# A change to a kernel

A Trainium2 kernel in raw Bass. Each change is traced through the code before it is run; then its result is given, and at the end why.

## The inputs

From the reference program:

~~~python
kernel_name = 'mk_sandwich_d2_jaxref_r8_2873a3'
~~~

The reference program's inputs, by name, type and shape:

~~~text
L0_attn_X: float32 [8, 256, 128]
L0_attn_Wq: float32 [128, 1024]
L0_attn_Wk: float32 [128, 256]
L0_attn_Wv: float32 [128, 256]
L0_attn_Wpost: float32 [1024, 128]
L0_ffn_router_w: float32 [128, 16]
L0_ffn_router_b: float32 [16]
L0_ffn_w1: float32 [16, 128, 256]
L0_ffn_b1: float32 [16, 256]
L0_ffn_w2: float32 [16, 256, 128]
L0_ffn_b2: float32 [16, 128]
L1_attn_ln_w: float32 [4, 128]
L1_attn_ln_b: float32 [4, 128]
L1_attn_in_w: float32 [4, 128, 644]
L1_attn_conv_w: float32 [4, 4, 384]
L1_attn_conv_b: float32 [4, 384]
L1_attn_dt_bias: float32 [4, 4]
L1_attn_A_log: float32 [4, 4]
L1_attn_Dp: float32 [4, 4]
L1_attn_norm_w: float32 [4, 256]
L1_attn_out_w: float32 [4, 256, 128]
L1_ffn_g1: float32 [128]
L1_ffn_be1: float32 [128]
L1_ffn_mix_w: float32 [128, 128]
L1_ffn_mix_b: float32 [128]
L1_ffn_g2: float32 [128]
L1_ffn_be2: float32 [128]
L1_ffn_router_w: float32 [128, 8]
L1_ffn_w1: float32 [8, 128, 512]
L1_ffn_b1: float32 [8, 512]
L1_ffn_w2: float32 [8, 512, 128]
L1_ffn_b2: float32 [8, 128]
~~~

## The kernel

This version passes the check below. Parts that the changes do not touch are left out, as marked.

~~~python
from contextlib import ExitStack
import concourse.bass as bass
from concourse import mybir
F32 = mybir.dt.float32
F32R = mybir.dt.float32r
ALU = mybir.AluOpType
ACT = mybir.ActivationFunctionType
AX = mybir.AxisListType
P = 128
EPS = 1e-5
def wait(eng, sem, value):
    if isinstance(value, int) and value <= 0:
        return
    eng.wait_ge(sem, value)
# ... lines 15 to 19 left out
def chain(eng, sem, start=0):
    count = [start]
    def link(ins):
        count[0] += 1
        ins.then_inc(sem, 1)
        eng.wait_ge(sem, count[0])
    link.count = count
    return link
# ... lines 28 to 37 left out
    def sb(self, name, shape, dt=F32):
        return self.tensors.enter_context(self.nc.sbuf_tensor(name, shape, dt))
# ... lines 40 to 44 left out
def layer_norm_stats(v, mem, name, src, ready=lambda t: None):
    bn, merged = mem.sem(name + "_bn"), mem.sem(name + "_merged")
    for half in range(2):
# ... lines 48 to 55 left out
        v.tensor_scalar(mem.var[:, 8 * half:8 * half + 8], mem.mv[:, 8 * half:8 * half + 8, 1], EPS, None,
                        ALU.add).then_inc(mem.var_ready, 1)
def layer_norm_power(g, mem, rstd_ready):
    for half in range(2):
        cols = slice(8 * half, 8 * half + 8)
        g.wait_ge(mem.var_ready, half + 1)
        g.tensor_tensor(mem.rstd[:, cols], mem.var[:, cols], mem.neg_half[:, cols], ALU.pow).then_inc(rstd_ready, 1)
def attention(nc, mem, x_all, w, later_loads):
# ... lines 64 to 76 left out
    S = ps[:, 0:4, :].rearrange("p b (w t) -> p (b w) t", t=256).rearrange("p (s w) t -> p s w t", s=2)
# ... lines 78 to 86 left out
    names = "qk_mm q_sb k_sb s_mm max_ready p_ready t_mm pT_sb o_mm r_ready a_ready aT_mm aT_sb"
    s = {n: mem.sem("a1_" + n) for n in names.split()}
    with nc.Block() as block:
# ... lines 90 to 113 left out
        def _(pe):
# ... lines 115 to 125 left out
            def emit(back, here):
# ... lines 127 to 133 left out
                if back(3):
                    k3, j3, b3 = back(3)
                    pe.wait_ge(s["a_ready"], k3 + 1)
# ... lines 137 to 191 left out
        def _(v):
            def copies(k, j, b):
# ... lines 194 to 198 left out
                if j % 2 == 0:
                    wait(v, s["s_mm"], k - 2)
                    Kh = K[:, (j // 2) % 2, :]
                    v.tensor_scalar(Kh, Kp, E ** -0.5, None, ALU.mult).then_inc(s["k_sb"], 1)
                    v.wait_ge(s["k_sb"], b * (2 * G) + (j // 2 * 2 + 1))
                    v.scalar_tensor_tensor(out=Kl[:, (j // 2) % 2, :], in0=Kp, scalar=E ** -0.5, in1=Kh.bitcast(F32),
                                           op0=ALU.mult, op1=ALU.subtract).then_inc(s["k_sb"], 1)
            def emit(back, here):
# ... lines 207 to 221 left out
                if back(2):
                    k2, j2, b2 = back(2)
                    v.wait_ge(s["p_ready"], k2 + 1)
                    wait(v, s["a_ready"], k2)
# ... lines 226 to 229 left out
                    v.tensor_tensor(At[:, j2 % 2, :].rearrange("p (w e) -> p w e", w=W), O,
                                    rden[:].rearrange("p (w o) -> p w o", o=1).broadcast_to([P, W, E]),
                                    ALU.mult).then_inc(s["a_ready"], 1)
# ... lines 233 to 238 left out
    with nc.Block() as block:
# ... lines 240 to 263 left out
        def _(v):
            for t in range(NT):
                v.tensor_scalar(r_all[:, t, :], x_all[:, t, :], mem.mv[:, t, 0:1], rstd[:, t:t + 1],
                                ALU.subtract, ALU.mult).then_inc(n["n_sb"], 1)
            v.wait_ge(n["n_sb"], NT)
            for c in range(CH):
                v.wait_ge(n["pt_mm"], c + 1)
                tiles = r_all[:, 4 * c:4 * c + 4, :].rearrange("p t d -> p (t d)")
                v.tensor_tensor(tiles, tiles, ps[:, 2 + c % 2, :], ALU.add).then_inc(n["r_sb"], 1)
            v.wait_ge(n["r_sb"], CH)
    add_layer_norm(nc, mem, "a3", r_all, x_all)
def add_layer_norm(nc, mem, name, r_all, x_all):
    rstd_ready, norm_step, x_step = mem.sem(name + "_rstd"), mem.sem(name + "_norm"), mem.sem(name + "_x")
    mem.var_ready = mem.sem(name + "_var")
    def add(eng, q):
        eng.wait_ge(norm_step, 4 * q + 4)
        part = slice(4 * q, 4 * q + 4)
        return eng.tensor_tensor(x_all[:, part, :], x_all[:, part, :], r_all[:, part, :], ALU.add).then_inc(x_step, 1)
    with nc.Block() as block:
        @block.vector
        def _(v):
            layer_norm_stats(v, mem, name, lambda t: r_all[:, t, :])
            for t in range(16):
                v.wait_ge(rstd_ready, t // 8 + 1)
                v.tensor_scalar(r_all[:, t, :], r_all[:, t, :], mem.mv[:, t, 0:1], mem.rstd[:, t:t + 1],
                                ALU.subtract, ALU.mult).then_inc(norm_step, 1)
            for q in (2, 3):
                add(v, q)
            v.wait_ge(x_step, 4)
        @block.gpsimd
        def _(g):
            layer_norm_power(g, mem, rstd_ready)
            for q in (0, 1):
                add(g, q)
            g.wait_ge(x_step, 4)
def normalised_transposes(nc, mem, name, x_all, nT, parts, width, products, weights_in, weights_n, pre=None,
# ... lines 300 to 302 left out
    mem.var_ready = mem.sem(name + "_var_ready")
# ... lines 304 to 310 left out
    def group(g):
        return slice(g * 512, (g + 1) * 512)
    with nc.Block() as block:
        @block.vector
        def _(v):
# ... lines 316 to 324 left out
            for g in range(GROUPS):
                v.wait_ge(rstd_ready, g // 2 + 1)
                wait(v, nT_mm, g - 1)
                for u in range(4):
                    t = 4 * g + u
                    v.tensor_scalar(ntile[:, g % 2, u, :], x_all[:, t, :], mem.mv[:, t, 0:1], mem.rstd[:, t:t + 1],
                                    ALU.subtract, ALU.mult).then_inc(n_ready, 1)
# ... lines 332 to 336 left out
            if add_to is not None:
                for g in range(GROUPS):
                    v.wait_ge(l_mm, g + 1)
                    tiles = add_to[:, 4 * g:4 * g + 4, :].rearrange("p t d -> p (t d)")
                    v.tensor_tensor(tiles, tiles, results[:, group(g)], ALU.add).then_inc(sum_sb, 1)
# ... lines 342 to 346 left out
        def _(pe):
            pe.wait_ge(weights_in, weights_n)
            def product(g):
# ... lines 350 to 352 left out
                for t in range(4 * g, 4 * g + 4):
                    for j, (still, moving) in enumerate(products):
# ... lines 355 to 371 left out
        def _(a):
            def copied(dst, g, done):
                if pre is None:
                    a.copy(dst, ps[:, g % 2, :]).then_inc(done, 1)
                else:
                    a.activation(dst, ps[:, g % 2, :], ACT.Identity, bias=pre[1], scale=pre[0]).then_inc(done, 1)
# ... lines 378 to 390 left out
def route(nc, mem, name, experts, top, normalised, bias, b2, acc):
# ... lines 392 to 405 left out
    with nc.Block() as block:
        @block.vector
        def _(v):
            link = chain(v, mem.sem(name + "_route_step"))
            flat = mem.r_logits[:, 0:N]
            if bias is not None:
                link(v.tensor_tensor(L, tile3(ps[:, 2, :]), bias.rearrange("p (o e) -> p o e", o=1).broadcast_to(
                    [P, NT, experts]), ALU.add))
            else:
                link(v.tensor_copy(flat, ps[:, 2, 0:N]))
# ... lines 416 to 418 left out
            link(v.tensor_tensor(tile3(mem.r_exp), L, best[:, :, 0:1].broadcast_to([P, NT, experts]), ALU.subtract))
            v.sem_inc(centred, 1)
            kth = best[:, :, top - 1:top].broadcast_to([P, NT, experts])
            link(v.tensor_tensor(above, L, kth, ALU.is_gt))
            link(v.tensor_tensor(equal, L, kth, ALU.is_equal))
            link(v.tensor_reduce(small[:, 0, :], above, AX.X, ALU.add))
            link(v.tensor_scalar(small[:, 1, :], small[:, 0, :], -1.0, float(top), ALU.mult, ALU.add))
            link(v.tensor_tensor_scan(mem.r_seen[:, 0:N], mem.keep[experts][:, 0:N], mem.r_equal[:, 0:N], 0.0,
                                      ALU.mult, ALU.add))
            link(v.tensor_tensor(seen, seen, over_experts(small[:, 1, :]), ALU.is_le))
            link(v.tensor_tensor(seen, seen, equal, ALU.mult))
            link(v.tensor_tensor(seen, seen, above, ALU.add))
            v.wait_ge(exp_ready, 1)
            ex = tile3(mem.r_exp)
            link(v.tensor_tensor(gates, ex, seen, ALU.mult))
            link(v.tensor_reduce(small[:, 2, :], gates if normalised else ex, AX.X, ALU.add))
            link(v.reciprocal(small[:, 3, :], small[:, 2, :]))
            v.tensor_tensor(gates, gates, over_experts(small[:, 3, :]), ALU.mult).then_inc(gates_ready, 1)
# ... lines 437 to 462 left out
def mixture(nc, mem, name, parts, acc, w1, w2, b1T, gate_of, func, first=None):
# ... lines 464 to 474 left out
    with nc.Block() as block:
# ... lines 476 to 501 left out
        def _(pe):
            def emit(now, back):
                if now:
# ... lines 505 to 508 left out
                    for h in range(HALF):
                        half, chunk = slice(h * P, (h + 1) * P), slice(c * 512, (c + 1) * 512)
# ... lines 511 to 538 left out
        def _(v):
# ... lines 540 to 546 left out
            def emit(now, back):
                if back:
# ... lines 549 to 551 left out
                    for t in range(4):
                        tok = 4 * c + t
                        last = v.scalar_tensor_tensor(out=acc[:, tok, :], in0=Y[:, c % 2, t * P:(t + 1) * P],
                                                      scalar=gate_of(tok, i, u), in1=acc[:, tok, :],
                                                      op0=ALU.mult, op1=ALU.add)
# ... lines 557 to 567 left out
def add_tokens(nc, mem, name, tokens, more):
    done = mem.sem(name + "_done")
    with nc.Block() as block:
        @block.vector
        def _(v):
            for q in range(4):
                part = slice(4 * q, 4 * q + 4)
                v.tensor_tensor(tokens[:, part, :], tokens[:, part, :], more[:, part, :], ALU.add).then_inc(done, 1)
            v.wait_ge(done, 4)
LOG1P = (0.9999999954, -0.4999990399, 0.3333000404, -0.2495455887, 0.1967811726, -0.153118631,
         0.1061426468, -0.05706420072, 0.0199071609, -0.003256378468)
C_DTB, C_A, C_DP, C_CW, C_CB, C_LNW, C_LNB = 0, 4, 8, 12, 24, 27, 28
C_ALL = 32
class Steps:
    def __init__(self, eng, sem, per):
        self.eng, self.sem, self.per = eng, sem, per
    def at(self, turn):
        self.turn, self.j = turn, 0
    def link(self, ins):
        self.mark(ins)
        self.join()
    def mark(self, ins):
        self.j += 1
        assert self.j <= self.per
        ins.then_inc(self.sem, 1)
    def join(self):
        self.eng.wait_ge(self.sem, self.turn * self.per + self.j)
    def end(self):
        assert self.j == self.per, (self.j, self.per)
def layers_in(sp, mem, t, loaded):
    for i, name in enumerate(("dt_bias", "A_log", "Dp")):
        sp.dma_start(mem.layer_rows[:, i, :, :], t["L1_attn_" + name].rearrange("(o l) h -> o l h", o=1).broadcast_to(
            [P, 4, 4])).then_inc(loaded, 16)
    sp.dma_start(mem.in_all[:], t["L1_attn_in_w"].rearrange("l d e -> d l e")).then_inc(loaded, 16)
    sp.dma_start(mem.out_all[:], t["L1_attn_out_w"].rearrange("l (c p) d -> p (l c) d", p=P)).then_inc(loaded, 16)
def columns_and_masks(nc, mem, rows, cols, vec_in_n):
    exp_ready, masks, mask_step = mem.sem("mc_exp"), mem.sem("mc_masks"), mem.sem("mc_mask_step")
    vec_mm, vec_sb = mem.sem("vec_mm"), mem.sem("vec_sb")
    with nc.Block() as block:
        @block.tensor
        def _(pe):
            pe.wait_ge(mem.vec_in, vec_in_n)
            for i in range(2):
                pe.transpose(mem.ps[:, i, 0:P], rows[i][:], mem.ident[:]).then_inc(vec_mm, 1)
        @block.scalar
        def _(a):
            for i in range(2):
                a.wait_ge(vec_mm, i + 1)
                a.copy(cols[i][:], mem.ps[:, i, 0:P]).then_inc(vec_sb, 1)
            a.wait_ge(mem.layers_loaded, 5 * 16)
            a.activation(mem.layer_rows[:, 1, :, :], mem.layer_rows[:, 1, :, :], ACT.Exp).then_inc(exp_ready, 1)
            a.wait_ge(exp_ready, 1)
        @block.gpsimd
        def _(g):
            for m in (mem.upto, mem.after):
                g.memset(m[:], 1.0).then_inc(mask_step, 1)
            g.memset(mem.eps4[:], 4 * EPS).then_inc(mask_step, 1)
            g.wait_ge(mask_step, 3)
            g.affine_select(out=mem.upto[:], in_=mem.upto[:], pattern=[[1, P]], compare_op=ALU.is_ge, fill=0.0,
                            base=0, channel_multiplier=-1).then_inc(masks, 1)
            g.affine_select(out=mem.after[:], in_=mem.after[:], pattern=[[-1, P]], compare_op=ALU.is_gt, fill=0.0,
                            base=0, channel_multiplier=1).then_inc(masks, 1)
            g.wait_ge(masks, 2)
def mamba_constants(v, mem, at):
    L = 4
    tab, out_all, raw = mem.layers, mem.out_all, mem.layer_rows
    link = chain(v, mem.sem("mc_step"))
    link(v.memset(tab[:], 0.0))
    link(v.memset(mem.xp[:], 0.0))
    link(v.tensor_scalar(tab[:, :, C_CW:C_CW + 12], at["conv_w"].rearrange("p (l k) -> p l k", l=L), 0.5, None, ALU.mult))
    link(v.tensor_scalar(tab[:, :, C_CB:C_CB + 3], at["conv_b"].rearrange("p (l k) -> p l k", l=L), 0.5, None, ALU.mult))
    link(v.tensor_copy(tab[:, :, C_LNW], at["ln_w"]))
    link(v.tensor_copy(tab[:, :, C_LNB], at["ln_b"]))
    link(v.tensor_copy(tab[:, :, C_DTB:C_DTB + 4], raw[:, 0, :, :]))
    link(v.tensor_copy(tab[:, :, C_DP:C_DP + 4], raw[:, 2, :, :]))
    link(v.tensor_scalar(tab[:, :, C_A:C_A + 4], raw[:, 1, :, :], -1.0, None, ALU.mult))
    for c in range(2 * L):
        link(v.tensor_scalar(out_all[:, c, :], out_all[:, c, :], at["norm_w"][:, c:c + 1], None, ALU.mult))
def mamba(nc, mem, xm):
    UNITS, Q = 16, 4
    IN = 644
    ps, ident = mem.ps, mem.ident
    xnp, dtp = ps[:, 0, :], ps[:, 0, 0:4 * Q]
    Xp = [ps[:, 1, :], ps[:, 2, :], ps[:, 1, :]]
    Zp = [ps[:, 0, :], ps[:, 2, :]]
    Dps = ps[:, 3, :].rearrange("p (h t) -> p h t", h=4)
    Gp = ps[:, 4, 0:P]
    xBp, cump, outp = ps[:, 5, 0:320], ps[:, 5, 320:328], ps[:, 5, 384:384 + P]
    Yp, Ip = ps[:, 6, 0:256], ps[:, 6, 256:512]
    Sp, yTp = ps[0:64, 7, 0:256], ps[:, 7, 256:512]
    tab, in_all, out_all = mem.layers, mem.in_all, mem.out_all
# ... lines 659 to 665 stand in the diff
        return x.rearrange("p (h n) -> p h n", h=4)
    def over(x, n):
        return x.rearrange("p (h o) -> p h o", o=1).broadcast_to([P, 4, n])
    def schedule(eng, norm, front, tile, late):
        for piece in range(Q):
            norm(0, 0, 0, piece)
        for piece in range(Q):
            front(0, 0, 0, piece)
            norm(1, 0, 1, piece)
        def body(i):
            last = isinstance(i, int) and i == UNITS // 2 - 1
            for u in range(2):
                for q in range(Q):
                    def back(l, u=u, q=q):
                        j = u * Q + q - l
                        if j >= 0:
                            return i * 2 * Q + j, j % Q, j // Q, i * 2 + j // Q, i
                        if isinstance(i, int) and i == 0:
                            return None
                        j += 2 * Q
                        return (i - 1) * 2 * Q + j, j % Q, j // Q, (i - 1) * 2 + j // Q, i - 1
                    tile(back)
                    if u == 0:
                        front(i * 2 + 1, i, 1, q)
                        if not last:
                            norm(i * 2 + 2, i + 1, 0, q)
                    elif not last:
                        front(i * 2 + 2, i + 1, 0, q)
                        norm(i * 2 + 3, i + 1, 1, q)
                    late(back)
        body(0)
        with eng.Fori(1, UNITS // 2 - 1) as i:
            body(i)
        body(UNITS // 2 - 1)
        for l0 in range(2):
            def back(l, l0=l0):
                if l <= l0:
                    return None
                k = UNITS * Q + l0 - l
                return k, k % Q, (k // Q) % 2, k // Q, UNITS // 2 - 1
            tile(back)
            late(back)
    with nc.Block() as block:
        @block.tensor
        def _(pe):
            def norm(M, i, u, piece):
                if piece == 3:
                    pe.wait_ge(s["xn_ready"], M * Q + Q)
                    wait(pe, s["g_ready"], M * 2 - 1)
                    for q in range(Q):
                        last = pe.transpose(xnp[:, q * P:(q + 1) * P], m.xn[:, q, :], ident[:])
                    last.then_inc(s["xnT_mm"], 1)
            def front(M, i, u, piece):
                l = i // 2
                if piece == 0:
                    pe.wait_ge(s["xnT_sb"], M + 1)
                    pe.wait_ge(s["wx_ready"], M + 1)
                    wait(pe, s["g_ready"], M * 2)
                    wait(pe, s["x_sb"], M * 3)
# ... lines 725 to 731 left out
                if piece == 1:
                    pe.wait_ge(s["x_sb"], M * 3 + 1)
                    pe.matmul(Xp[2], m.Wx[:, u, 2 * P:3 * P], m.xnT[:, u, :], start=True, stop=True).then_inc(s["x_mm"], 1)
                if piece == 2:
                    pe.wait_ge(s["dt_step"], M + 1)
                    pe.wait_ge(s["x_sb"], M * 3 + 2)
                    for half in range(2):
# ... lines 739 to 741 left out
                        last.then_inc(s["z_mm"], 1)
            def tile(back):
# ... lines 744 to 761 left out
                                  stop=True).then_inc(s["y_mm"], 1)
                if back(0):
                    k, q, u, M, i = back(0)
                    tok = slice(q * P, (q + 1) * P)
                    pe.wait_ge(s["am_ready"], k + 1)
                    wait(pe, s["e_ready"], k)
                    for h in range(4):
                        last = pe.matmul(Dps[:, h, :], m.am[:, q % 2, h, :], mem.upto[:], start=True, stop=True)
                    last.then_inc(s["d_mm"], 1)
                if back(1):
                    k, q, u, M, i = back(1)
                    if q % 2 == 0:
                        pe.wait_ge(s["dtxw_ready"], (M * 2) + (q // 2 + 1))
                        wait(pe, s["yT_sb"], k)
                        pe.matmul(Sp, m.xB[:, q % 2, 256:320], m.dtxw[:], start=True, stop=True).then_inc(s["y_mm"], 1)
                if back(0):
                    k, q, u, M, i = back(0)
                    tok = slice(q * P, (q + 1) * P)
                    pe.wait_ge(s["silu_ready"], M * 4 + 4)
                    wait(pe, s["gm_ready"], k)
                    pe.matmul(Gp, m.xs[0:64, u, 2, tok], m.CT[0:64, u, tok], start=True, stop=True).then_inc(s["g_mm"], 1)
                    wait(pe, s["xb_sb"], k)
                    wait(pe, s["x_done"], k - 2)
                    for c in range(2):
                        pe.transpose(xBp[:, c * P:(c + 1) * P], m.xs[:, u, c, tok], ident[:])
                    pe.transpose(xBp[:, 256:320], m.xs[0:64, u, 2, tok], ident[0:64, 0:64])
                    pe.matmul(cump[:, 0:4], mem.upto[:], m.a[:, u, q, :], start=True, stop=True)
                    pe.matmul(cump[:, 4:8], mem.after[:], m.a[:, u, q, :], start=True, stop=True).then_inc(s["xb_mm"], 1)
            def late(back):
                if back(2):
                    k, q, u, M, i = back(2)
                    l = i // 2
                    pe.wait_ge(s["yT_sb"], k + 1)
                    if not back(0):
                        pe.wait_ge(s["x_done"], k)
                    pe.wait_ge(s["xb_sb"], k + 3 if back(0) else UNITS * Q)
                    for c in range(2):
                        last = pe.matmul(outp, m.yT[:, q % 2, c, :],
                                         out_all[:, l * 2 + c, :],
                                         start=(c == 0), stop=(c == 1))
                    last.then_inc(s["out_mm"], 1)
            schedule(pe, norm, front, tile, late)
        @block.scalar
        def _(a):
            def norm(M, i, u, piece):
                if piece == 3:
                    lc = m.lc[:, u, :]
                    a.wait_ge(s["xnT_mm"], M + 1)
                    a.wait_ge(s["lc_ready"], M + 1)
                    a.activation(m.xnT[:, u, :], xnp, ACT.Identity, bias=lc[:, C_LNB:C_LNB + 1],
                                 scale=lc[:, C_LNW:C_LNW + 1]).then_inc(s["xnT_sb"], 1)
            def front(M, i, u, piece):
                lc = m.lc[:, u, :]
                def evacuate(c):
                    a.wait_ge(s["x_mm"], M * 3 + (c + 1))
                    if c == 0:
                        wait(a, s["silu_ready"], M * 4)
                    src = Xp[c]
                    a.activation(m.xc[:, c, :], src, ACT.Identity, bias=lc[:, C_CB + c:C_CB + c + 1],
# ... lines 821 to 827 stand in the diff
                    wait(a, s["g_ready"], M * 2 + half)
                    a.activation(m.zt[:], Zp[half], ACT.Tanh, scale=0.5).then_inc(s["zt_ready"], 1)
                if piece == 0:
                    evacuate(0)
                if piece == 1:
# ... lines 833 to 846 stand in the diff
                    a.wait_ge(s["yT_mm"], k + 1)
                    wait(a, s["out_mm"], k - 1)
                    a.copy(m.yT[:, q % 2, :, :].rearrange("p c t -> p (c t)"), yTp).then_inc(s["yT_sb"], 1)
                if back(0):
                    k, q, u, M, i = back(0)
                    a.wait_ge(s["d_mm"], k + 1)
                    wait(a, s["m_ready"], k - 1)
                    a.activation(m.E[:, q % 2, :], ps[:, 3, :], ACT.Exp).then_inc(s["e_ready"], 1)
                if back(1):
                    k, q, u, M, i = back(1)
                    if q % 2 == 0:
                        a.wait_ge(s["y_mm"], k + 1)
                        a.copy(m.state[:], Sp).then_inc(s["s_sb"], 1)
                if back(0):
                    k, q, u, M, i = back(0)
                    a.wait_ge(s["xb_mm"], k + 1)
                    wait(a, s["y1_ready"], k - 1)
                    a.activation(m.ec[:, q % 2, :], cump, ACT.Exp).then_inc(s["ec_ready"], 1)
                    wait(a, s["y_mm"], k - 1)
                    wait(a, s["y0_ready"], k - 1)
                    a.copy(m.xB[:, q % 2, :], xBp).then_inc(s["xb_sb"], 1)
                if back(2):
                    k, q, u, M, i = back(2)
                    wait(a, s["rs_ready"], k - 1)
                    a.activation(m.junk[:, q % 2, :], m.y2[:, q % 2, :], ACT.Square, scale=1.0 / 16,
                                 accum_out=m.ssq[:, q % 2, :]).then_inc(s["sq_ready"], 1)
            schedule(a, norm, front, tile, lambda back: None)
# ... lines 874 to 880 stand in the diff
                l, base = i // 2, (i % 2) * 8 + u * 4
                if piece == 0:
                    st.at(M)
                    wait(v, s["x_done"], M * Q - 12)
                    wait(v, s["a_ready"], M - 1)
                    v.tensor_scalar(m.lc[:, u, :], tab[:, l, :], 1.0, None, ALU.mult).then_inc(s["lc_ready"], 1)
                    for q in range(Q):
                        st.mark(v.bn_stats(m.stats[:, q, :], xm[:, base + q, :]))
                    st.join()
                    wait(v, s["x_mm"], M * 3 - 3)
                    v.tensor_scalar(m.Wx[:, u, :], in_all[:, l, 256:640], 1.0, None, ALU.mult).then_inc(s["wx_ready"], 1)
                    for q in range(Q):
                        st.mark(v.bn_aggr(m.mv[:, q, :], m.stats[:, q, :]))
                    st.join()
                    v.tensor_scalar(m.veps[:], m.mv[:, :, 1], EPS, None, ALU.add).then_inc(s["var_ready"], 1)
                    st.end()
                if piece == 1:
                    wait(v, s["xnT_mm"], M)
                    v.wait_ge(s["rstd_ready"], M + 1)
                    for q in range(Q):
                        v.tensor_scalar(m.xn[:, q, :], xm[:, base + q, :], m.mv[:, q, 0:1], m.rstd[:, q:q + 1],
                                        ALU.subtract, ALU.mult).then_inc(s["xn_ready"], 1)
# ... lines 903 to 919 stand in the diff
                def gate(half):
                    v.wait_ge(s["zt_ready"], M * 2 + (half + 1))
                    v.scalar_tensor_tensor(out=m.g[:, u, 2 * half:2 * half + 2, :].rearrange("p q e -> p (q e)"),
                                           in0=m.zt[:], scalar=1.0, in1=Zp[half], op0=ALU.add,
                                           op1=ALU.mult).then_inc(s["g_ready"], 1)
                if piece == 0:
                    wait(v, s["y0_ready"], M * Q - 4)
                    v.tensor_scalar(m.Dp[:, u, :], tab[:, l, C_DP:C_DP + 4], 1.0, None, ALU.mult).then_inc(s["dp_ready"], 1)
                if piece == 1:
                    v.wait_ge(s["dt_mm"], M + 1)
                    v.tensor_tensor(m.x4[:], dtp.rearrange("p (q h) -> p q h", q=Q),
                                    lc[:, C_DTB:C_DTB + 4].rearrange("p (o h) -> p o h", o=1).broadcast_to([P, Q, 4]),
                                    ALU.add).then_inc(s["dt_step"], 1)
                    v.wait_ge(s["dt_step"], M + 1)
# ... lines 934 to 948 stand in the diff
                    wait(v, s["am_ready"], M * Q - 4)
# ... lines 950 to 968 stand in the diff
                    v.wait_ge(s["y_mm"], k + 1)
                    v.wait_ge(s["y0_ready"], k + 1)
                    wait(v, s["y2_ready"], k - 1)
                    y1 = m.y1[:, q % 2, :]
                    if q % 2 == 0:
                        v.tensor_tensor(y1, m.y0[:, q % 2, :], Yp, ALU.add).then_inc(s["y1_ready"], 1)
                    else:
                        ys.at(M * 2 + q // 2)
                        ys.link(v.tensor_tensor(heads(m.yi[:]), heads(Ip), over(m.ec[:, q % 2, 0:4], 64), ALU.mult))
                        ys.link(v.tensor_tensor(m.yi[:], m.yi[:], m.y0[:, q % 2, :], ALU.add))
                        v.tensor_tensor(y1, m.yi[:], Yp, ALU.add).then_inc(s["y1_ready"], 1)
                if back(0):
                    k, q, u, M, i = back(0)
                    v.wait_ge(s["g_mm"], k + 1)
                    v.tensor_tensor(m.Gm[:], Gp, mem.upto[:], ALU.mult).then_inc(s["gm_ready"], 1)
                    v.wait_ge(s["gm_ready"], k + 1)
                    v.wait_ge(s["e_ready"], k + 1)
                    wait(v, s["y_mm"], k - 1)
                    v.tensor_tensor(m.M[:, q % 2, :, :], heads(m.E[:, q % 2, :]),
                                    m.Gm[:].rearrange("p (o t) -> p o t", o=1).broadcast_to([P, 4, P]),
                                    ALU.mult).then_inc(s["m_ready"], 1)
            def late(back):
                if back(2):
                    k, q, u, M, i = back(2)
                    v.wait_ge(s["out_mm"], k + 1)
                    v.wait_ge(s["rs_ready"], k + 1)
                    tok = (i % 2) * 8 + (u * 4 + q)
                    v.scalar_tensor_tensor(out=xm[:, tok, :], in0=outp, scalar=m.rs[:, q % 2, :], in1=xm[:, tok, :],
                                           op0=ALU.mult, op1=ALU.add).then_inc(s["x_done"], 1)
            schedule(v, norm, front, tile, late)
            v.wait_ge(s["x_done"], UNITS * Q)
        @block.gpsimd
        def _(g):
            rs = Steps(g, s["rs_step"], 1)
            def scale_decays(k, q, u, M):
                g.wait_ge(s["a_ready"], M + 1)
                wait(g, s["d_mm"], k - 1)
                g.tensor_tensor(m.am[:, q % 2, :, :], mem.after[:].rearrange("p (o t) -> p o t", o=1).broadcast_to([P, 4, P]),
                                over(m.a[:, u, q, :], P), ALU.mult).then_inc(s["am_ready"], 1)
            def norm(M, i, u, piece):
                if piece == 0:
                    g.wait_ge(s["var_ready"], M + 1)
# ... lines 1011 to 1016 stand in the diff
                if back(1):
                    k, q, u, M, i = back(1)
                    g.wait_ge(s["y1_ready"], k + 1)
                    wait(g, s["sq_ready"], k - 1)
                    g.tensor_tensor(m.y2[:, q % 2, :], m.y1[:, q % 2, :], m.g[:, u, q, :], ALU.mult).then_inc(s["y2_ready"], 1)
                if back(0):
                    k, q, u, M, i = back(0)
                    if q < Q - 1:
                        scale_decays(k + 1, q + 1, u, M)
                    g.wait_ge(s["xb_sb"], k + 1)
                    wait(g, s["y_mm"], k - 1)
                    g.tensor_tensor(heads(m.dtx[:, q % 2, :]), heads(m.xB[:, q % 2, 0:256]), over(m.sp[:, u, q, :], 64),
                                    ALU.mult).then_inc(s["dtx_ready"], 1)
                    if q % 2 == 0:
                        g.wait_ge(s["dtx_ready"], k + 1)
                        g.wait_ge(s["ec_ready"], k + 1)
                        wait(g, s["y_mm"], k - 1)
                        g.tensor_tensor(heads(m.dtxw[:]), heads(m.dtx[:, q % 2, :]), over(m.ec[:, q % 2, 4:8], 64),
                                        ALU.mult).then_inc(s["dtxw_ready"], 1)
                if back(2):
                    k, q, u, M, i = back(2)
                    rs.at(k)
                    g.wait_ge(s["sq_ready"], k + 1)
                    wait(g, s["x_done"], k - 1)
                    rs.link(g.tensor_tensor(m.rt[:, q % 2, :], m.ssq[:, q % 2, :], mem.eps4[:, 0:1], ALU.add))
                    g.tensor_tensor(m.rs[:, q % 2, :], m.rt[:, q % 2, :], mem.neg_half[:, 0:1], ALU.pow).then_inc(s["rs_ready"], 1)
                if back(0):
                    k, q, u, M, i = back(0)
                    g.wait_ge(s["dp_ready"], M + 1)
                    wait(g, s["y1_ready"], k - 1)
                    g.tensor_tensor(heads(m.y0[:, q % 2, :]), heads(m.xB[:, q % 2, 0:256]),
                                    over(m.Dp[:, u, :], 64), ALU.mult).then_inc(s["y0_ready"], 1)
            schedule(g, norm, front, tile, lambda back: None)
def normalise(nc, mem, name, src, dst):
    rstd_ready, done = mem.sem(name + "_rstd"), mem.sem(name + "_done")
    mem.var_ready = mem.sem(name + "_var")
    with nc.Block() as block:
        @block.vector
        def _(v):
            layer_norm_stats(v, mem, name, lambda t: src[:, t, :])
            for t in range(16):
                v.wait_ge(rstd_ready, t // 8 + 1)
                v.tensor_scalar(dst[:, t, :], src[:, t, :], mem.mv[:, t, 0:1], mem.rstd[:, t:t + 1],
                                ALU.subtract, ALU.mult).then_inc(done, 1)
            v.wait_ge(done, 16)
        @block.gpsimd
        def _(g):
            layer_norm_power(g, mem, rstd_ready)
class Buffers:
    pass
def mixture_buffers(mem, name):
    mem.hidden = mem.sb(name + "_hidden", [P, 2, 2, 512])
    mem.W1h, mem.W1l = mem.sb(name + "_W1h", [P, 2, 256], F32R), mem.sb(name + "_W1l", [P, 2, 256], F32R)
    return mem.sb(name + "_high", [P, 2048], F32R), mem.sb(name + "_low", [P, 2048], F32R)
def program(nc, t, out):
    with ExitStack() as ctx:
        mem = Memory(nc, ctx)
        NT = 16
        x_all = mem.sb("x_all", [P, NT, P])
        mem.ps = ctx.enter_context(nc.psum_tensor("ps", [P, 8, 512], F32))
        mem.big_a = mem.sb("big_a", [P, 2048])
        mem.tokens_b = mem.sb("tokens_b", [P, NT, P])
        mem.tokens_a = mem.sb("tokens_a", [P, NT, P])
        mem.ident = mem.sb("ident", [P, P])
        mem.neg_half = mem.sb("neg_half", [P, NT])
        mem.stats = mem.sb("stats", [P, NT, 6])
        mem.mv, mem.var, mem.rstd = mem.sb("mv", [P, NT, 2]), mem.sb("var", [P, NT]), mem.sb("rstd", [P, NT])
        mem.stage_a = mem.sb("stage_a", [P, 2, 4, P])
        w = {}
        mem.r_logits, mem.r_above, mem.r_equal, mem.r_seen, mem.r_exp, mem.gates = (
            mem.sb(n, [P, 256]) for n in ("r_logits", "r_above", "r_equal", "r_seen", "r_exp", "gates"))
        mem.best, mem.r_small, mem.gatesT = mem.sb("best", [P, NT, 8]), mem.sb("r_small", [P, 4, NT]), mem.sb("gatesT", [16, NT * P])
        mem.keep = {e: mem.sb(f"keep{e}", [P, NT * e]) for e in (16, 8)}
        mem.layers, mem.layer_rows = mem.sb("layers", [P, 4, C_ALL]), mem.sb("layer_rows", [P, 3, 4, 4])
        mem.in_all, mem.out_all = mem.sb("in_all", [P, 4, 644]), mem.sb("out_all", [P, 8, P])
        mem.upto, mem.after, mem.eps4 = mem.sb("upto", [P, P]), mem.sb("after", [P, P]), mem.sb("eps4", [P, 1])
        mem.xp = mem.sb("xp", [P, 3, 2, 259])
        mem.W1, mem.W2 = mem.sb("W1", [P, 2, 256]), mem.sb("W2", [P, 2, 2, P])
        mem.bias = mem.sb("bias", [P, 2, 2])
# ... lines 1096 to 1101 left out
        mem.vec_in, mem.layers_loaded = mem.sem("vec_in"), mem.sem("layers_loaded")
        rows_zero, keep_zero = mem.sem("rows_zero"), mem.sem("keep_zero")
        mem.x_in, mem.consts_ready = [mem.sem(f"x_in{g}") for g in range(4)], mem.sem("consts_ready")
# ... lines 1105 to 1112 left out
        mem.stage_c = mem.sb("stage_c", [P, 2, 512])
        mem.Q, mem.K = mem.sb("Q", [P, 2, 2, P], F32R), mem.sb("K", [P, 2, 256], F32R)
        mem.Ql, mem.Kl = mem.sb("Ql", [P, 2, 2, P], F32R), mem.sb("Kl", [P, 2, 256], F32R)
        mem.probs, mem.probsT = mem.sb("probs", [P, 2, 4, 256]), mem.sb("probsT", [P, 2, 2, 4, P])
        mem.Atile = mem.sb("Atile", [P, 2, 256])
        mem.nm, mem.den, mem.rden = mem.sb("nm", [P, 2, 4]), mem.sb("den", [P, 4, 4]), mem.sb("rden", [P, 4])
        mem.big_b, mem.big_c = mem.sb("big_b", [P, 8 * 2048]), mem.sb("big_c", [P, 4096])
# ... lines 1120 to 1148 left out
            sp.dma_start(w["b2_1"][:], t["L1_ffn_b2"]).then_inc(mem.vec_in, 16)
            layers_in(sp, mem, t, mem.layers_loaded)
        with nc.Block() as block:
            @block.sync
            def _(sp):
                x = t["L0_attn_X"].rearrange("b (t p) d -> p (b t) d", p=P)
                for g in range(4):
                    sp.dma_start(x_all[:, 4 * g:4 * g + 4, :], x[:, 4 * g:4 * g + 4, :]).then_inc(mem.x_in[g], 16)
                sp.dma_start(w["Wv"][:], t["L0_attn_Wv"]).then_inc(w["attn_in"], 16)
                wk = t["L0_attn_Wk"].rearrange("d (g e) -> d g e", g=4)
                for r in range(2):
                    sp.dma_start(w["Wkk"][:, :, r, :], wk).then_inc(w["attn_in"], 16)
                sp.dma_start(w["Wq"][:], t["L0_attn_Wq"]).then_inc(w["attn_in"], 16)
                sp.dma_start(w["Wpost"][:], t["L0_attn_Wpost"].rearrange("(c p) d -> p c d", p=P)).then_inc(w["attn_in"], 16)
            @block.vector
            def _(v):
                for i in range(2):
                    v.memset(rows[i][:], 0.0).then_inc(rows_zero, 1)
                v.memset(w["ones"][:], 1.0)
                for e in (16, 8):
                    v.memset(mem.keep[e][:], 1.0).then_inc(keep_zero, 1)
                v.wait_ge(keep_zero, 2)
                for e in (16, 8):
                    v.memset(mem.keep[e][:].rearrange("p (t e) -> p t e", e=e)[:, :, 0:1], 0.0).then_inc(keep_zero, 1)
                v.wait_ge(keep_zero, 4)
            @block.gpsimd
            def _(g):
                g.memset(mem.neg_half[:], -0.5)
                g.memset(mem.ident[:], 0.0).then_inc(ident_zero, 1)
                g.wait_ge(ident_zero, 1)
                g.affine_select(out=mem.ident[:], in_=mem.ident[:], pattern=[[-1, P]], compare_op=ALU.not_equal,
                                fill=1.0, base=0, channel_multiplier=1).then_inc(mem.consts_ready, 1)
        attention(nc, mem, x_all, w, later_loads)
        mem.end_phase()
        nT, acc = mem.big_a[:], mem.tokens_a
        mem.phase()
        columns_and_masks(nc, mem, rows, cols, vec_in_n)
        parts = mixture_buffers(mem, "e")
        normalised_transposes(nc, mem, "e0", x_all, nT, parts, 16, [(None, w["router0"][:])], mem.vec_in, vec_in_n)
        route(nc, mem, "e1", 16, 4, True, w["rb0"][:], w["b2_0"][:], acc)
        gates0 = mem.gates[:, 0:NT * 16]
        mixture(nc, mem, "e2", parts, acc, t["L0_ffn_w1"].rearrange("(i u) h f -> i u h f", u=2),
                t["L0_ffn_w2"].rearrange("(i u) f h -> i u f h", u=2), cols[0][:, b1_at[0]:b1_at[0] + 36],
                lambda tok, i, u: gates0[:, bass.ds(i * 2 + (tok * 16 + u), 1)], ACT.Gelu,
                first=lambda v: mamba_constants(v, mem, at))
        add_layer_norm(nc, mem, "e3", acc, x_all)
        mem.end_phase()
        xm = mem.tokens_a
        normalise(nc, mem, "m0", x_all, xm)
        mem.phase()
        mem.m = m = Buffers()
        m.lc = mem.sb("m_lc", [P, 2, C_ALL])
        m.Dp = mem.sb("m_Dp", [P, 2, 4])
        m.Wx = mem.sb("m_Wx", [P, 2, 384])
        m.stats = mem.sb("m_stats", [P, 4, 6])
        m.mv = mem.sb("m_mv", [P, 4, 2])
        m.veps = mem.sb("m_veps", [P, 4])
        m.rstd = mem.sb("m_rstd", [P, 4])
# ... lines 1207 to 1212 stand in the diff
        m.zt = mem.sb("m_zt", [P, 512])
        m.g = mem.sb("m_g", [P, 2, 4, 256])
        m.x4 = mem.sb("m_x4", [P, 4, 4])
        m.ax = mem.sb("m_ax", [P, 4, 4])
        m.eu = mem.sb("m_eu", [P, 4, 4])
        m.poly = mem.sb("m_poly", [P, 4, 4])
        m.sp = mem.sb("m_sp", [P, 2, 4, 4])
        m.a = mem.sb("m_a", [P, 2, 4, 4])
        m.am = mem.sb("m_am", [P, 2, 4, P])
        m.E = mem.sb("m_E", [P, 2, 512])
        m.Gm = mem.sb("m_Gm", [P, P])
        m.M = mem.sb("m_M", [P, 2, 4, P])
        m.ec = mem.sb("m_ec", [P, 2, 8])
        m.xB = mem.sb("m_xB", [P, 2, 320])
        m.dtx = mem.sb("m_dtx", [P, 2, 256])
        m.dtxw = mem.sb("m_dtxw", [P, 256])
        m.y0 = mem.sb("m_y0", [P, 2, 256])
        m.state = mem.sb("m_state", [64, 256])
        m.yi = mem.sb("m_yi", [P, 256])
        m.y1 = mem.sb("m_y1", [P, 2, 256])
        m.y2 = mem.sb("m_y2", [P, 2, 256])
        m.junk = mem.sb("m_junk", [P, 2, 256])
        m.ssq = mem.sb("m_ssq", [P, 2, 1])
        m.rt = mem.sb("m_rt", [P, 2, 1])
        m.rs = mem.sb("m_rs", [P, 2, 1])
        m.yT = mem.sb("m_yT", [P, 2, 2, P])
        mamba(nc, mem, xm)
        mem.end_phase()
        add_layer_norm(nc, mem, "m2", xm, x_all)
        x2 = mem.tokens_b
        mem.phase()
        parts = mixture_buffers(mem, "f")
        normalise(nc, mem, "f0", x_all, x2)
        normalised_transposes(nc, mem, "f1", x2, nT, None, P,
                              [(None, mem.ident[:]), (None, w["mix_w"][:]), (w["ones"][:], w["mix_b"][:])],
                              mem.vec_in, vec_in_n, pre=(at["g1"], at["be1"]), add_to=x2)
        normalised_transposes(nc, mem, "f3", x2, nT, parts, 8, [(None, w["router1"][:])], mem.vec_in, vec_in_n,
                              pre=(at["g2"], at["be2"]))
        route(nc, mem, "f4", 8, 2, False, None, w["b2_1"][:], acc)
        gates1 = mem.gates[:, 0:NT * 8]
        mixture(nc, mem, "f5", parts, acc, t["L1_ffn_w1"].rearrange("e h (s f) -> e s h f", s=2),
                t["L1_ffn_w2"].rearrange("e (s f) h -> e s f h", s=2), cols[0][:, b1_at[1]:b1_at[1] + 36],
                lambda tok, i, u: gates1[:, bass.ds(i + tok * 8, 1)], ACT.Silu)
        add_tokens(nc, mem, "f6", acc, x2)
        add_layer_norm(nc, mem, "f7", acc, x_all)
        mem.end_phase()
        with nc.Block() as block:
            @block.sync
            def _(sp):
                sp.dma_start(out.rearrange("b (t p) d -> p (b t) d", p=P), x_all[:]).then_inc(out_done, 16)
                sp.wait_ge(out_done, 16)
_INS = ['L0_attn_X', 'L0_attn_Wq', 'L0_attn_Wk', 'L0_attn_Wv', 'L0_attn_Wpost', 'L0_ffn_router_w', 'L0_ffn_router_b',
        'L0_ffn_w1', 'L0_ffn_b1', 'L0_ffn_w2', 'L0_ffn_b2', 'L1_attn_ln_w', 'L1_attn_ln_b', 'L1_attn_in_w',
        'L1_attn_conv_w', 'L1_attn_conv_b', 'L1_attn_dt_bias', 'L1_attn_A_log', 'L1_attn_Dp', 'L1_attn_norm_w',
        'L1_attn_out_w', 'L1_ffn_g1', 'L1_ffn_be1', 'L1_ffn_mix_w', 'L1_ffn_mix_b', 'L1_ffn_g2', 'L1_ffn_be2',
        'L1_ffn_router_w', 'L1_ffn_w1', 'L1_ffn_b1', 'L1_ffn_w2', 'L1_ffn_b2']
_OUTS = [((8, 256, 128), 'float32')]
def kernel(**inputs):
# ... lines 1271 to 1285 left out
~~~

## The check

Each version is built for the chip and then run in the instruction-level simulator with its race detector on. The run must end, and the outputs must be finite and agree with the reference within bounds. A version can fail by a data race, a semaphore race, a deadlock, NaN or inf, wrong values, a read of memory that it has not written, or a refusal by the build. The simulator fills memory that was never written with NaN and refuses most reads of bytes that still belong to an earlier tile. The race detector takes semaphore waits and drains, with what follows from them, as order. Queue order serves between TensorE's matmuls and transposes, except in the row-tile case below; on another engine it does not order a compute instruction's write after an earlier compute instruction's read, whatever the distance. It also counts as data races, when nothing orders them, two engines on one PSUM bank and 32-partition quadrant, reads included; two matmuls from different row tiles of one tiling mode into one bank and quadrant; and two Pool instructions in which different Q7 cores both read or both write the same 16 partitions, the cores being counted from each operand's start partition. A wait on an engine's compute instruction covers its earlier compute instructions. Most reads of SBUF or PSUM bytes last written under another tensor's name are refused, padding included.

## Change 1, to the kernel above

~~~diff
--- before.py
+++ after.py
@@ -659,7 +659,7 @@
     m = mem.m
     s = {n: mem.sem("m_" + n) for n in (
         "lc_ready dp_ready wx_ready stat_step var_ready rstd_ready xn_ready xnT_mm xnT_sb x_mm x_sb dt_mm dt_step ax_ready "
-        "u_ready a_ready z_mm zt_ready g_ready conv_step conv_ready th_ready silu_ready am_ready d_mm g_mm xb_mm "
+        "u_ready a_ready z_mm zt_ready g_ready conv_step conv_ready product_ready sum_step th_ready silu_ready am_ready d_mm g_mm xb_mm "
         "e_ready ec_ready xb_sb gm_ready m_ready dtx_ready dtxw_ready y0_ready y_mm s_sb y1_step y1_ready y2_ready "
         "sq_ready rs_step rs_ready yT_mm yT_sb out_mm x_done").split()}
     def heads(x, n=64):
@@ -821,7 +821,10 @@
                                  scale=lc[:, C_CW + 9 + c:C_CW + 10 + c])
                     a.copy(mem.xp[:, c, :, 3:259], src.rearrange("p (b t) -> p b t", b=2)).then_inc(s["x_sb"], 1)
                 def tanh(c):
-                    a.wait_ge(s["conv_ready"], M * 3 + (c + 1))
+                    if c:
+                        a.wait_ge(s["conv_ready"], M * 2 + c)
+                    else:
+                        a.wait_ge(s["sum_step"], M * 3 + 3)
                     a.activation(m.th[:, c, :], m.xc[:, c, :], ACT.Tanh).then_inc(s["th_ready"], 1)
                 def tanh_z(half):
                     a.wait_ge(s["z_mm"], M * 2 + (half + 1))
@@ -833,14 +836,18 @@
                     evacuate(1)
                     a.wait_ge(s["ax_ready"], M + 1)
                     a.activation(m.eu[:], m.ax[:], ACT.Exp, scale=-1.0).then_inc(s["u_ready"], 1)
+                    wait(a, s["sum_step"], M * 3)
+                    for tap in range(3):
+                        a.activation(m.taps[:, tap, :].rearrange("p (b t) -> p b t", b=2), mem.xp[:, 0, :, tap:tap + 256],
+                                     ACT.Copy, scale=lc[:, C_CW + tap * 3:C_CW + tap * 3 + 1]).then_inc(s["product_ready"], 1)
                 if piece == 2:
                     evacuate(2)
-                    tanh(0)
+                    tanh(1)
                     tanh_z(0)
                 if piece == 3:
-                    tanh(1)
                     tanh_z(1)
                     tanh(2)
+                    tanh(0)
             def tile(back):
                 if back(2):
                     k, q, u, M, i = back(2)
@@ -874,7 +881,7 @@
         @block.vector
         def _(v):
             st = Steps(v, s["stat_step"], 8)
-            cs = Steps(v, s["conv_step"], 6)
+            cs = Steps(v, s["conv_step"], 4)
             dt = Steps(v, mem.sem("m_dt_chain"), 11)
             ys = Steps(v, s["y1_step"], 2)
             def norm(M, i, u, piece):
@@ -903,17 +910,15 @@
             def front(M, i, u, piece):
                 lc = m.lc[:, u, :]
                 l = i // 2
-                def conv(c):
-                    v.wait_ge(s["x_sb"], M * 3 + (c + 1))
+                def tap_sum(c, tap):
                     xc = m.xc[:, c, :].rearrange("p (b t) -> p b t", b=2)
-                    for tap in range(3):
-                        ins = v.scalar_tensor_tensor(out=xc, in0=mem.xp[:, c, :, tap:tap + 256],
-                                                     scalar=lc[:, C_CW + tap * 3 + c:C_CW + tap * 3 + c + 1], in1=xc,
-                                                     op0=ALU.mult, op1=ALU.add)
-                        if tap < 2:
-                            cs.link(ins)
-                        else:
-                            ins.then_inc(s["conv_ready"], 1)
+                    ins = v.scalar_tensor_tensor(out=xc, in0=mem.xp[:, c, :, tap:tap + 256],
+                                                 scalar=lc[:, C_CW + tap * 3 + c:C_CW + tap * 3 + c + 1], in1=xc,
+                                                 op0=ALU.mult, op1=ALU.add)
+                    if tap < 2:
+                        cs.mark(ins)
+                    else:
+                        ins.then_inc(s["conv_ready"], 1)
                 def silu(c, rows, out):
                     v.scalar_tensor_tensor(out=out, in0=m.th[rows, c, :], scalar=1.0, in1=m.xc[rows, c, :],
                                            op0=ALU.add, op1=ALU.mult).then_inc(s["silu_ready"], 1)
@@ -934,15 +939,25 @@
                     v.scalar_tensor_tensor(out=m.ax[:], in0=m.x4[:], scalar=-1.0, in1=m.x4[:], op0=ALU.mult,
                                            op1=ALU.max).then_inc(s["ax_ready"], 1)
                     cs.at(M)
-                    conv(0)
-                    conv(1)
+                    v.wait_ge(s["x_sb"], M * 3 + 2)
+                    for tap in range(3):
+                        tap_sum(1, tap)
+                        if tap < 2:
+                            cs.join()
                 if piece == 2:
                     dt.at(M)
                     v.wait_ge(s["u_ready"], M + 1)
                     dt.link(v.tensor_scalar(m.poly[:], m.eu[:], LOG1P[9], None, ALU.mult))
-                    for c in LOG1P[8::-1]:
-                        dt.link(v.scalar_tensor_tensor(out=m.poly[:], in0=m.poly[:], scalar=c, in1=m.eu[:],
+                    for n, c in enumerate(LOG1P[8::-1]):
+                        dt.mark(v.scalar_tensor_tensor(out=m.poly[:], in0=m.poly[:], scalar=c, in1=m.eu[:],
                                                        op0=ALU.add, op1=ALU.mult))
+                        if n >= 6:
+                            if n == 6:
+                                v.wait_ge(s["x_sb"], M * 3 + 3)
+                            else:
+                                cs.join()
+                            tap_sum(2, n - 6)
+                        dt.join()
                     dt.link(v.scalar_tensor_tensor(out=m.sp[:, u, :, :], in0=m.x4[:], scalar=0.0, in1=m.poly[:],
                                                    op0=ALU.max, op1=ALU.add))
                     dt.end()
@@ -950,19 +965,18 @@
                     v.tensor_tensor(m.a[:, u, :, :], m.sp[:, u, :, :],
                                     lc[:, C_A:C_A + 4].rearrange("p (o h) -> p o h", o=1).broadcast_to([P, Q, 4]),
                                     ALU.mult).then_inc(s["a_ready"], 1)
-                    conv(2)
                     v.wait_ge(s["th_ready"], M * 3 + 1)
                     wait(v, s["y_mm"], M * Q - 4)
-                    silu(0, slice(0, P), m.xs[:, u, 0, :])
+                    silu(1, slice(0, P), m.xs[:, u, 1, :])
                     wait(v, s["y2_ready"], M * Q - 4)
                     gate(0)
                 if piece == 3:
+                    gate(1)
                     v.wait_ge(s["th_ready"], M * 3 + 2)
-                    silu(1, slice(0, P), m.xs[:, u, 1, :])
-                    gate(1)
-                    v.wait_ge(s["th_ready"], M * 3 + 3)
                     silu(2, slice(0, 64), m.xs[0:64, u, 2, :])
                     silu(2, slice(64, P), m.CT[0:64, u, :])
+                    v.wait_ge(s["th_ready"], M * 3 + 3)
+                    silu(0, slice(0, P), m.xs[:, u, 0, :])
             def tile(back):
                 if back(1):
                     k, q, u, M, i = back(1)
@@ -1011,6 +1025,11 @@
                     wait(g, s["xn_ready"], M * Q)
                     g.tensor_tensor(m.rstd[:], m.veps[:], mem.neg_half[:, 0:Q], ALU.pow).then_inc(s["rstd_ready"], 1)
             def front(M, i, u, piece):
+                taps = {2: (0, 1), 3: (2,)}.get(piece, ())
+                for tap in taps:
+                    g.wait_ge(s["product_ready"], M * 3 + (tap + 1))
+                    wait(g, s["sum_step"], M * 3 + tap)
+                    g.tensor_tensor(m.xc[:, 0, :], m.xc[:, 0, :], m.taps[:, tap, :], ALU.add).then_inc(s["sum_step"], 1)
                 if piece == 3:
                     scale_decays(M * Q, 0, u, M)
             def tile(back):
@@ -1207,6 +1226,7 @@
         m.xn = mem.sb("m_xn", [P, 4, P])
         m.xnT = mem.sb("m_xnT", [P, 2, 512])
         m.xc = mem.sb("m_xc", [P, 3, 512])
+        m.taps = mem.sb("m_taps", [P, 3, 512])
         m.th = mem.sb("m_th", [P, 3, 512])
         m.xs = mem.sb("m_xs", [P, 2, 3, 512])
         m.CT = mem.sb("m_CT", [64, 2, 512])
~~~

### Trace

1. The diff, hunk by hunk.
 - Semaphores `product_ready` and `sum_step` are added.
 - ACT `tanh(c)`: waits become `conv_ready` M*2+c for c=1,2 and `sum_step` M*3+3 for c=0.
 - ACT piece 1: three scaled copies of `mem.xp[:, 0]` into `m.taps`. Pieces 2 and 3: tanh order becomes 1, 2, 0.
 - DVE: `cs` goes from 6 to 4 steps; `conv` becomes `tap_sum`; channel 1 runs in piece 1, channel 2 inside the log1p chain.
 - DVE: silu order becomes 1, 2, 2, 0; `gate(1)` moves first in piece 3.
 - Pool: `front` adds the three taps into `m.xc[:, 0]`.
 - A new buffer `m_taps` [P, 3, 512], 6144 bytes per partition.

2. Semaphore names. Does any wait name a semaphore that is missing? Both new names are in the split list. `product_ready` is raised only by ACT, three times per M, and `sum_step` only by Pool, three per M. One raiser each, with values M*3+1..M*3+3, so no count can be met by a foreign increment.

3. `conv_ready`. Channel 1 raises it to M*2+1 on its last tap, channel 2 to M*2+2. ACT waits for M*2+1 in `tanh(1)` and M*2+2 in `tanh(2)`. For M=0: 1 and 2; M=7: 15 and 16; M=15: 31 and 32. Exact.

4. DVE step counts. `cs.at(M)`: channel 1 marks j=1 and 2 with joins. Channel 2 runs at n=6, 7, 8 of the nine coefficients in `LOG1P[8::-1]`: n=6 marks j=3, n=7 joins at 4M+3 and marks j=4, n=8 joins at 4M+4 and raises `conv_ready`. Four marks fit `per=4`. The `dt` chain stays 1+9+1 = 11, and `dt.join()` still follows each mark. Each in-place update of `m.xc` waits for the one before.

5. Can the new waits deadlock? DVE at n=6 waits for `x_sb` M*3+3, from `evacuate(2)`, the first ACT work in piece 2. That needs `x_mm` M*3+3, for which PE needs only `x_sb` M*3+1. `tanh(1)` needs DVE's piece 1. `tanh_z(1)` needs `g_ready` M*2+1 from `gate(0)`, which needs `th_ready` M*3+1, given by `tanh(1)`. `tanh(0)` needs Pool's third sum, which comes first in Pool's piece 3 and needs ACT's piece 1. DVE's last silu follows. No cycle.

6. `th_ready`: raised for channels 1, 2, 0. DVE waits +1 then reads channel 1, +2 then channel 2, +3 then channel 0. The order matches.

7. `m.xc[:, 0]`. ACT writes it in `evacuate(0)`; Pool waits for `product_ready` M*3+1, a later ACT instruction, which covers the earlier one. Pool's second and third sums wait for `sum_step` M*3+1 and M*3+2. The next `evacuate(0)` waits for `silu_ready` M*4, and silu(0) is now the fourth and last. Covered in both directions.

8. Reuse of `m.taps`: ACT waits for `sum_step` M*3, all of Pool's earlier reads. Reuse of `mem.xp[:, 0]`: ACT's next copy waits for `silu_ready`, behind `tanh(0)`, `sum_step` and `product_ready`, so the old reads have ended. `m.lc`: DVE rewrites a slot two M later, after its own wait for `th_ready` of the old M, which follows the product reads.

9. Operands. `ACT.Copy` takes a [P,1] pointer scale from `lc`; the Trainium skill's ScalarE page gives scale as an immediate or a per-partition pointer. Pool touches only SBUF. Columns 0..2 of `mem.xp` come from `mamba_constants`' memset, columns 3..258 from the copy, so all bytes read by taps 0..2 have writers under that name. `m_taps` is written before Pool reads it. The space total cannot be formed; growth is 6 KiB.

10. What orders ACT's reads of `mem.xp[:, 0, :, tap:tap + 256]` after ACT's own `a.copy(mem.xp[:, c, :, 3:259], ...)` with c=0? Before the change DVE read them, behind `v.wait_ge(s["x_sb"], M * 3 + (c + 1))`. That wait went with `conv(0)`. ACT has no wait for `x_sb`. Its waits between copy and product are `x_mm` M*3+2, `ax_ready` M+1 and `sum_step` M*3, plus any from a tile between.

11. Trace M=0. `schedule` runs `front(0,0,0,0)`, `norm(1,0,1,0)`, `front(0,0,0,1)` with no tile. ACT: `evacuate(0)` (`x_sb` becomes 1), `evacuate(1)` (`x_sb` 2), wait for `ax_ready` 1, `Exp`, then `sum_step` 0 is skipped, then the products. Does `ax_ready` 1 imply the copy finished? DVE raises it after `dt_mm` 1, with no `x_sb` wait before; its new `v.wait_ge(s["x_sb"], M * 3 + 2)` stands after the `ax_ready` instruction. DVE's `norm(1)` piece 0 has `x_mm` at 0, skipped. PE's printed piece 0 waits are `xnT_sb`, `wx_ready`, `g_ready` and `x_sb` M*3 = 0; its `x_sb` M*3+1 wait stands in piece 1. The few PE lines that raise the first `x_mm` and `dt_mm` are left out; the printed piece-1 wait suggests that none waits for `x_sb` sooner. So the read after write at M=0 rests on ACT's queue order.

12. Is a middle trip the same? For M=6 a tile with q=1 stands between pieces 0 and 1. There ACT copies `m.yT` for tile k-2, PE's `Sp` matmul waits for that `yT_sb`, and ACT waits for the resulting `y_mm`. This wait follows an ACT instruction later than the `xp` copy, so the copy is covered. The hole is in the prologue, M=0, and probably M=1, where no `yT` copy exists yet at q=1.

13. Does ACT queue order suffice? The Trainium skill's VectorE page says that a same-engine read after write can be stale without a semaphore and gives the case of a ScalarE accumulator as the next scale; ScalarE's strict FIFO speaks of order of issue. Distance helps in one Vector measurement there, and here two evacuation instructions and an `Exp` stand between. The check counts waits and drains as order and among compute instructions exempts only TensorE's matmuls and transposes, except in the row-tile case, so distance would not serve.

14. Weighing: counts, orders, reuse and operands close. The unordered pair is ACT's write of `mem.xp[:, 0]` and ACT's product reads at M=0, present on every schedule unless a left-out PE line waits for `x_sb`. Values would probably be right, so a data race is the likeliest first failure.

Verdict before the run: it fails with a data race (chance of passing: 32 in 100).

### Result

The version failed with a data race.

~~~text
RaceCondition: Single-core race (core 0)
READ(xp) without proper synchronization with prior op WRITE(xp) which is Activation instruction #483, but this READ is only synchronized with Activation instructions through #481.
Prior Instruction I-5273 : ACT TensorCopy out=[dt.float32@xp_set+3:[[1554, 128], [259, 2], [1, 256]]] in=[dt.float32@ps_set+512:[[4096, 128], [1, 512]]]  update:S[m_x_sb]++1
Current Instruction I-5279 : ACT Activation out=[dt.float32@m_taps_set:[[1536, 128], [1, 512]]] in=[dt.float32@xp_set:[[1554, 128], [259, 2], [1, 256]], 0, dt.float32@m_lc_set+12:[[64, 128], [1, 1]], 0] func=ActivationFunctionType.Copy  update:S[m_product_ready]++1
~~~

## Trying a fix

Step 10 names the missing wait and step 11 the trip. In the message, write I-5273, Activation #483, is `evacuate(0)`'s copy to `xp` at offset 3; read I-5279 is the tap-0 product, synchronized only through #481. ACT needs its own `x_sb` wait before the three products.

~~~diff
--- before.py
+++ after.py
@@ -837,4 +837,5 @@
                     a.wait_ge(s["ax_ready"], M + 1)
                     a.activation(m.eu[:], m.ax[:], ACT.Exp, scale=-1.0).then_inc(s["u_ready"], 1)
+                    a.wait_ge(s["x_sb"], M * 3 + 2)
                     wait(a, s["sum_step"], M * 3)
                     for tap in range(3):
~~~

When the wait is reached, ACT has issued exactly M*3+2 copies that raise `x_sb`, and `evacuate(2)` comes later, so the count is exact and cannot deadlock. It covers `evacuate(0)`'s copy for all three tap reads. The next overwrite of `xp` stays behind `silu_ready`. The remaining risk is a second fault hidden by the first, in the new channel order or in the Pool sums; the counts and reuses recounted there close. Chance of passing: 87 in 100.

The patched version passed the check.

The run confirms, in the simulator (the patched version was not run on a chip), that the added ScalarE wait closes the race and that no second fault was hidden. It cures the fault: ScalarE now waits for the copies themselves. `M * 3 + 2` also waits for `evacuate(1)`'s copy, which the products do not read; `M * 3 + 1` would name the needed copy. The overlap with that later copy's end is given up, and every part of the change is kept.

## Why change 1 failed

The deciding rule is the check's: waits and drains order, and among compute instructions queue order serves only between TensorE's matmuls and transposes, except in the row-tile case. Before the change the Vector engine did these reads behind `v.wait_ge(s["x_sb"], M * 3 + (c + 1))` in `conv(c)`.

For a chip, the Trainium skill's VectorE page measures stale same-engine reads on the Vector engine and for a ScalarE accumulator used as the next scale. Harm to this pair, with instructions between, is unclear.

The trace in hindsight. The verdict was right and by the real cause. Steps 10 and 11 decided it and hold: the wait went with `conv(0)`, and `ax_ready` is raised before the Vector engine's new `x_sb` wait.

Recounted: four `cs` marks, eleven `dt` steps, two `conv_ready` and three `sum_step` increments per M all hold.

Step 11 rested on left-out PE lines that raise the first `x_mm` and `dt_mm`. The message bears its reading out: the read is synchronized only through #481, and the printed code leaves no trip but M=0 for that. Step 12's "probably M=1" is false. On every trip from M=1 on, a tile with q=1 stands between pieces 0 and 1. In it the Vector engine waits for `e_ready` `k + 1`, which ScalarE raises after `evacuate(0)`'s copy, and only then does it raise `ax_ready`, for which ScalarE waits before the products. At M=1 that is `e_ready` 2. Step 12 is right that M=6 is covered; this second path covers it too. The passing run of the patched version agrees with steps 2 to 9 in the simulator. The trace named no second fault, and none showed.

To carry over. When reads move to the engine that writes the buffer, check whether the wait on the writer's semaphore was dropped with the old reader; on ScalarE this check does not count queue order between the write and the read.
